# A change to a kernel

A Trainium2 kernel in Tile for eight cores. Each change is traced through the code before it is run; then its result is given, and at the end why.

## The inputs

From the reference program:

~~~python
kernel_name = 'mk_flamingo_gated_d1_seqx_r8_8b3bd0'
~~~

The reference program's inputs, by name, type and shape, before any split over the cores:

~~~text
x: bfloat16 [2, 256, 256]
ctx_512: bfloat16 [2, 512, 64]
g_xattn: bfloat16 [1]
g_ffn: bfloat16 [1]
L0_xattn_Wq: bfloat16 [256, 256]
L0_xattn_Wkv_expand: bfloat16 [512, 64]
L0_xattn_Wout: bfloat16 [256, 256]
L0_ffn_router_weight: bfloat16 [64, 256]
L0_ffn_gate_up_proj: bfloat16 [64, 256, 192]
L0_ffn_down_proj: bfloat16 [64, 96, 256]
~~~

## The kernel

This version passes the check below.

~~~python
import numpy as np
import ml_dtypes
from concourse import mybir
import concourse.bass as bass
BF = mybir.dt.bfloat16
F32 = mybir.dt.float32
F16 = mybir.dt.float16
ACT = mybir.ActivationFunctionType
ALU = mybir.AluOpType
AX = mybir.AxisListType
GROUPS = [list(range(8))]
NEG = -1.0e30
def input_shard_spec():
    core = ("core_a", "core_b", "hbm")
    return {
        "x": ("core_a", ("core_b", "hbm"), None),
        "ctx_512": ("core_a", None, None),
        "L0_ffn_gate_up_proj": (core, None, None),
        "L0_ffn_down_proj": (core, None, None),
    }
SELM, THR, HM, T1 = 0, 128, 144, 148
SEL, ESEL, TRI, LOW, PERM, T2 = 0, 32, 160, 224, 288, 352
def _tables():
    p = np.arange(128)
    row = np.arange(64)
    tok = 4 * (row % 16) + row // 16
    a = np.zeros((128, T1), ml_dtypes.bfloat16)
    a[:, SELM : SELM + 128] = (p[None, :] % 32) == (p[:, None] % 32)
    thr = np.zeros((128, 2, 4), np.float32)
    for half in range(2):
        for b in range(4):
            thr[:, half, b] = 64 * b + tok[32 * half + p % 32]
    a[:, THR:HM] = thr.reshape(128, 8).view(ml_dtypes.bfloat16)
    a[:, HM:T1] = 0.25 * (((p[:, None] // 16) % 4) == np.arange(4)[None, :])
    b = np.zeros((128, T2), ml_dtypes.bfloat16)
    b[:, SEL : SEL + 32] = (p[:, None] % 32) == np.arange(32)[None, :]
    b[:, ESEL : ESEL + 128] = p[:, None] == (p // 16)[None, :]
    b[0:64, TRI : TRI + 64] = tok[:, None] <= tok[None, :]
    core = np.arange(8)
    b[:, LOW : LOW + 64] = -1.0 * (core[None, :] < core[:, None]).reshape(1, 64)
    b[0:64, PERM : PERM + 64] = row[:, None] == tok[None, :]
    return a, b
def kernel(tc, ins, outs):
    nc = tc.nc
    out = outs[0]
    x, ctx = ins["x"], ins["ctx_512"]
    wq, wkv, wo = ins["L0_xattn_Wq"], ins["L0_xattn_Wkv_expand"], ins["L0_xattn_Wout"]
    wr, wgu, wd = ins["L0_ffn_router_weight"], ins["L0_ffn_gate_up_proj"], ins["L0_ffn_down_proj"]
    t1, t2 = _tables()
    tab1_d = nc.inline_tensor(t1, name="tab1")
    tab2_d = nc.inline_tensor(t2, name="tab2")
    with (
        tc.sbuf_pool(name="sb", bufs=1) as sb,
        tc.psum_pool(name="ps", bufs=1) as ps,
        tc.manual_schedule(),
    ):
        def S(shape, dt, name):
            return sb.tile(shape, dt, name=name)
        def P(name, shape, dt, bank):
            return ps.tile(shape, dt, name=name, tag=f"bank{bank}", bufs=1)
        xh = [S([128, 8, 2, 32], BF, f"xh{h}") for h in range(2)]
        tots = S([64, 8, 1], F32, "tots")
        wv = S([8, 8, 64], BF, "wv")
        yr = S([128, 4, 9, 32], BF, "yr")
        fin = [S([128, 8, 32], BF, f"fin{t}") for t in range(4)]
        shared = [a[:] for a in xh] + [tots[:], wv[:], yr[:]] + [a[:] for a in fin]
        with tc.collective(replica_groups=GROUPS, shared_outs=shared, sems=14) as cc:
            def send(i, dst, src, **pattern):
                inc = cc.remote_dma_broadcast_einops(dst, src, remote_sem=cc.sems[i], **pattern)
                cc.wait_inc(cc.sems[i], inc, acquire=[dst])
            wm = S([128, 512], BF, "wm")
            nc.vector.memset(wm[:], 0.0)
            def warm(dst, n=1, start=False):
                for _ in range(n):
                    nc.tensor.matmul(dst, wm[:, 0:128], wm[:, 0 : dst.shape[-1]], start=start, stop=True, skip_group_check=True)
            x_s = S([64, 256], BF, "x_s")
            nc.sync.dma_start(out=x_s[:], in_=x[0, :, :])
            tab1 = S([128, T1], BF, "tab1_s")
            nc.scalar.dma_start(out=tab1[:], in_=tab1_d[:, :])
            wkv_s = S([128, 4, 64], BF, "wkv_s")
            nc.sync.dma_start(out=wkv_s[:], in_=wkv[:, :].rearrange("(t p) i -> p t i", p=128))
            wq_s = S([128, 2, 256], BF, "wq_s")
            nc.scalar.dma_start(out=wq_s[:], in_=wq[:, :].rearrange("(t p) i -> p t i", p=128))
            ctx_s = S([128, 2, 64], BF, "ctx_s")
            nc.sync.dma_start(out=ctx_s[:], in_=ctx[0, 0:256, :].rearrange("(t p) l -> p t l", p=128))
            gx_s = S([128, 2], BF, "gx_s")
            nc.sync.dma_start(out=gx_s[:, 0:1], in_=ins["g_xattn"][:].partition_broadcast(128))
            nc.sync.dma_start(out=gx_s[:, 1:2], in_=ins["g_ffn"][:].partition_broadcast(128))
            wo_s = S([128, 2, 256], BF, "wo_s")
            nc.sync.dma_start(out=wo_s[:], in_=wo[:, :].rearrange("(t p) i -> p t i", p=128))
            tab2 = S([128, T2], BF, "tab2_s")
            nc.sync.dma_start(out=tab2[:], in_=tab2_d[:, :])
            wr_s = S([64, 256], BF, "wr_s")
            nc.sync.dma_start(out=wr_s[:], in_=wr[:, :])
            wgu_s = S([128, 2, 2, 768], BF, "wgu_s")
            for k in range(2):
                for gu in range(2):
                    nc.sync.dma_start(
                        out=wgu_s[:, k, gu].rearrange("p (e i) -> p e i", e=8),
                        in_=wgu[:, k * 128 : (k + 1) * 128, gu * 96 : gu * 96 + 96].rearrange("e p i -> p e i"),
                    )
            wd_s = S([128, 6, 256], BF, "wd_s")
            nc.sync.dma_start(out=wd_s[:], in_=wd[:, :, :].rearrange("e i h -> (e i) h").rearrange("(p t) h -> p t h", p=128))
            ident = S([128, 128], BF, "ident")
            one = S([128, 128], BF, "one")
            nc.gpsimd.memset(one[:], 1.0)
            nc.gpsimd.affine_select(
                ident[:], one[:], [[-1, 128]], ALU.is_equal, 0.0, base=0, channel_multiplier=1
            )
            ident16 = S([64, 64], F16, "ident16")
            mhalf = S([64, 1], F32, "mhalf")
            nc.gpsimd.memset(mhalf[:], -0.5)
            eps = S([64, 1], F32, "eps")
            nc.gpsimd.memset(eps[:], 1e-5)
            kio = S([128, 256], BF, "kio")
            nc.gpsimd.iota(kio[:], [[1, 256]], base=0, channel_multiplier=0, allow_small_or_imprecise_dtypes=True)
            va = S([128, 2, 4, 65], BF, "va")
            nc.gpsimd.memset(va[:, :, :, 64:65], 1.0)
            pid = nc.gpsimd.partition_id()
            thr = S([128, 2], F32, "thr")
            nc.gpsimd.tensor_copy(
                thr[:], tab1[:, THR:HM].bitcast(F32).rearrange("p (h b) -> p h b", h=2)[:, :, bass.ds(pid % 4, 1)].rearrange("p h b -> p (h b)")
            )
            st1 = S([64, 6], F32, "st1")
            nc.vector.bn_stats(st1[:], x_s[:])
            mv1 = S([64, 2], F32, "mv1")
            nc.vector.bn_aggr(mv1[:], st1[:])
            ve1 = S([64, 1], F32, "ve1")
            nc.vector.tensor_scalar(ve1[:], mv1[:, 1:2], 1e-5, None, ALU.add)
            rstd1 = S([64, 1], F32, "rstd1")
            nc.gpsimd.tensor_tensor(rstd1[:], ve1[:], mhalf[:], ALU.pow)
            nc.gpsimd.tensor_copy(ident16[:], ident[0:64, 0:64])
            m01 = S([128, 128], BF, "m01")
            nc.gpsimd.memset(m01[:], 0.0)
            wt = S([128, 128], BF, "wt")
            nc.gpsimd.memset(wt[:], 0.0)
            om = [S([128, 4, 4, 16], BF, f"om{t}") for t in range(2)]
            for t in range(2):
                nc.gpsimd.memset(om[t][:], 0.0)
            low = S([64, 8], BF, "low")
            nc.gpsimd.tensor_copy(low[:], tab2[0:64, LOW : LOW + 64].rearrange("p (c r) -> p c r", c=8)[:, bass.ds(pid, 1), :].rearrange("p c r -> p (c r)"))
            mask = S([128, 2, 256], BF, "mask")
            for half in range(2):
                nc.vector.tensor_scalar(mask[:, half, :], kio[:], thr[:, half : half + 1], NEG, ALU.is_gt, ALU.mult)
            warm(P("wm_p", [128, 512], F32, 3)[:], 6, True)
            wkT_p = P("wkT_p", [64, 256], BF, 6)
            wvT_p = P("wvT_p", [64, 256], BF, 7)
            for t in range(4):
                nc.tensor.transpose((wkT_p, wvT_p)[t // 2][:, t % 2 * 128 : t % 2 * 128 + 128], wkv_s[:, t, :], ident[:])
            wkT = S([64, 256], BF, "wkT")
            wvT = S([64, 256], BF, "wvT")
            ctxT = S([64, 256], BF, "ctxT")
            wqT = [S([128, 256], BF, f"wqT{k}") for k in range(2)]
            xn = S([64, 256], BF, "xn")
            xnT = S([128, 2, 64], BF, "xnT")
            kT = [S([128, 256], BF, f"kT{t}") for t in range(2)]
            qb = [S([128, 2, 4, 32], BF, f"qb{X}") for X in range(2)]
            nc.vector.tensor_scalar(xn[:], x_s[:], mv1[:, 0:1], rstd1[:], ALU.subtract, ALU.mult)
            nc.scalar.copy(wvT[:], wvT_p[:])
            nc.vector.tensor_copy(wkT[:], wkT_p[:])
            wqT_p = [P(f"wqT_p{k}", [128, 256], BF, (5, 2)[k]) for k in range(2)]
            ctxT_p = P("ctxT_p", [64, 256], BF, 4)
            for k in range(2):
                for t in range(2):
                    nc.tensor.transpose(
                        wqT_p[k][:, t * 128 : (t + 1) * 128], wq_s[:, t, k * 128 : (k + 1) * 128], ident[:]
                    )
                if k == 0:
                    for t in range(2):
                        nc.tensor.transpose(ctxT_p[:, t * 128 : (t + 1) * 128], ctx_s[:, t, :], ident[:])
            xnT_p = P("xnT_p", [128, 2, 64], BF, 6)
            for k in range(2):
                nc.tensor.transpose(xnT_p[:, k, :], xn[:, k * 128 : (k + 1) * 128], ident[0:64, 0:64])
            nc.vector.tensor_copy(wqT[0][:], wqT_p[0][:])
            nc.scalar.copy(ctxT[:], ctxT_p[:])
            nc.vector.tensor_copy(wqT[1][:], wqT_p[1][:])
            nc.vector.tensor_copy(
                xnT[:].rearrange("p k (t j) -> p k t j", t=4), xnT_p[:].rearrange("p k (j t) -> p k t j", t=4)
            )
            s_p = [P(f"s_p{i}", [128, 2, 256], F32, i) for i in range(4)]
            kT_p = [P(f"kT_p{t}", [128, 256], F32, (7, 4)[t]) for t in range(2)]
            for t in range(2):
                nc.tensor.matmul(kT_p[t][:], wkT[:, t * 128 : (t + 1) * 128], ctxT[:], start=True, stop=True)
            v_p = P("v_p", [128, 2, 256], F32, 6)
            for kt in range(2):
                nc.tensor.matmul(v_p[:, kt, :], ctxT[:, kt * 128 : (kt + 1) * 128], wvT[:], start=True, stop=True)
            qT_p = P("qT_p", [128, 2, 64], F32, 5)
            for t in range(2):
                for k in range(2):
                    nc.tensor.matmul(
                        qT_p[:, t, :], wqT[k][:, t * 128 : (t + 1) * 128], xnT[:, k, :], start=(k == 0), stop=(k == 1)
                    )
            for i in range(4):
                rows = slice(64 * (i % 2), 64 * (i % 2) + 32)
                nc.tensor.matmul(
                    s_p[i][:], tab1[rows, SELM : SELM + 128], mask[rows], start=True, stop=False, skip_group_check=True
                )
            nc.scalar.copy(kT[0][:], kT_p[0][:])
            for X in range(2):
                nc.vector.tensor_tensor(
                    qb[X][:],
                    qT_p[:, :, 32 * X : 32 * X + 32].unsqueeze(2).broadcast_to([128, 2, 4, 32]),
                    tab1[:, HM : HM + 4].unsqueeze(1).unsqueeze(3).broadcast_to([128, 2, 4, 32]),
                    ALU.mult,
                )
            nc.scalar.copy(kT[1][:], kT_p[1][:])
            nc.scalar.copy(va[:, :, :, 0:64], v_p[:].rearrange("p t (a c) -> p t a c", a=4))
            tg = S([128, 2], F32, "tg")
            nc.scalar.activation(tg[:], gx_s[:], ACT.Tanh)
            def scores(X, i):
                rows = slice(64 * (i % 2), 64 * (i % 2) + 64)
                nc.tensor.matmul(
                    s_p[i][:, X, :],
                    qb[X][rows, i // 2].rearrange("p a q -> p (a q)"),
                    kT[i // 2][rows, :],
                    start=False,
                    stop=(X == 1),
                    skip_group_check=True,
                )
            for i in range(4):
                scores(0, i)
            woT_p = P("woT_p", [128, 2, 256], BF, 6)
            for t in range(2):
                for o in range(2):
                    nc.tensor.transpose(
                        woT_p[:, t, o * 128 : (o + 1) * 128], wo_s[:, o, t * 128 : (t + 1) * 128], ident[:]
                    )
            wrT_p = P("wrT_p", [128, 2, 64], BF, 7)
            for k in range(2):
                nc.tensor.transpose(wrT_p[:, k, :], wr_s[:, k * 128 : (k + 1) * 128], ident[0:64, 0:64])
            woT = S([128, 2, 256], BF, "woT")
            wrT = S([128, 2, 64], F16, "wrT")
            nm = [S([128, 1], F32, f"nm{n}") for n in range(8)]
            p_s = [S([128, 256], BF, f"p_s{n}") for n in range(8)]
            pT = [S([128, 2, 2, 128], BF, f"pT{n}") for n in range(4)]
            rc = [S([128, 4], F32, f"rc{X}") for X in range(2)]
            oT = [S([128, 2, 32], BF, f"oT{X}") for X in range(2)]
            y_p, o_p, pT_ps, oT_ps = {}, {}, {}, {}
            def neg_max(n):
                nc.vector.tensor_reduce(nm[n][:], s_p[n % 4][:, n // 4, :], AX.X, ALU.max, negate=True)
            def exps(n):
                nc.scalar.activation(p_s[n][:], s_p[n % 4][:, n // 4, :], ACT.Exp, bias=nm[n][:])
            def trans(m, bank):
                pT_ps[m] = P(f"pT_p{m}", [128, 2, 2, 128], BF, bank)
                for a in range(2):
                    for kt in range(2):
                        nc.tensor.transpose(
                            pT_ps[m][:, a, kt, :], p_s[2 * m + a][:, kt * 128 : (kt + 1) * 128], ident[:]
                        )
            def values(n):
                X, i = divmod(n, 4)
                for kt in range(2):
                    nc.tensor.matmul(
                        o_p[X][:, i, :], pT[n // 2][:, n % 2, kt, :], va[:, kt, i, :], start=(kt == 0), stop=(kt == 1)
                    )
            def norm(X, a):
                rows = slice(32 * a, 32 * a + 32)
                nc.vector.tensor_tensor(
                    om[X][rows, :, a, :],
                    o_p[X][rows, :, 16 * a : 16 * a + 16],
                    rc[X][rows].unsqueeze(2).broadcast_to([32, 4, 16]),
                    ALU.mult,
                )
            def project(X, bank):
                oT_ps[X] = P(f"oT_p{X}", [128, 2, 32], F32, bank)
                for t in range(2):
                    nc.tensor.matmul(
                        oT_ps[X][:, t, :],
                        om[X][:, 2 * t : 2 * t + 2].rearrange("p i a c -> p (i a c)"),
                        tab2[:, SEL : SEL + 32],
                        start=True,
                        stop=True,
                    )
            def residual(X, bank):
                y_p[X] = P(f"y_p{X}", [128, 512], F32, bank)
                if X == 0:
                    warm(y_p[X][:, 256:512], 1, True)
                nc.tensor.matmul(
                    y_p[X][0:32, 0:256], tab2[0:64, PERM + 32 * X : PERM + 32 * X + 32], x_s[:], start=True, stop=False
                )
            def output(X):
                for t in range(2):
                    nc.tensor.matmul(y_p[X][0:32, 0:256], oT[X][:, t, :], woT[:, t, :], start=False, stop=(t == 1))
            for n in range(2):
                neg_max(n)
                exps(n)
                scores(1, n)
            nc.vector.tensor_copy(wrT[:], wrT_p[:])
            neg_max(2)
            exps(2)
            neg_max(3)
            exps(3)
            residual(0, 5)
            dummy = y_p[0][:, 256:512]
            warm(dummy, 3)
            trans(0, 7)
            scores(1, 2)
            scores(1, 3)
            neg_max(4)
            nc.vector.tensor_copy(pT[0][:], pT_ps[0][:])
            nc.scalar.activation(woT[:], woT_p[:], ACT.Copy, scale=tg[:, 0:1])
            exps(4)
            trans(1, 4)
            warm(dummy, 2)
            neg_max(5)
            nc.vector.tensor_copy(pT[1][:], pT_ps[1][:])
            exps(5)
            neg_max(6)
            exps(6)
            o_p[0] = P("o_p0", [128, 4, 65], F32, 6)
            for n in range(4):
                values(n)
            nc.vector.reciprocal(rc[0][:], o_p[0][:, :, 64])
            neg_max(7)
            exps(7)
            for a in range(4):
                norm(0, a)
            trans(2, 7)
            nc.scalar.copy(pT[2][:], pT_ps[2][:])
            project(0, 4)
            nc.vector.tensor_copy(oT[0][:], oT_ps[0][:])
            trans(3, 2)
            nc.scalar.copy(pT[3][:], pT_ps[3][:])
            residual(1, 0)
            output(0)
            dummy = P("dummy", [128, 512], F32, 3)[:]
            o_p[1] = P("o_p1", [128, 4, 65], F32, 1)
            for n in range(4, 8):
                values(n)
            mv2 = [S([32, 2], F32, f"mv2{X}") for X in range(2)]
            rstd2 = [S([32, 1], F32, f"rstd2{X}") for X in range(2)]
            hTr = S([128, 2, 64], F16, "hTr")
            yx = [y_p[X][0:32, 0:256] for X in range(2)]
            def stats(X, between=None):
                st2 = S([32, 6], F32, f"st2{X}")
                nc.vector.bn_stats(st2[:], yx[X])
                nc.vector.bn_aggr(mv2[X][:], st2[:])
                if between:
                    between()
                ve2 = S([32, 1], F32, f"ve2{X}")
                nc.vector.tensor_scalar(ve2[:], mv2[X][:, 1:2], 1e-5, None, ALU.add)
                nc.gpsimd.tensor_tensor(rstd2[X][:], ve2[:], mhalf[0:32], ALU.pow)
            def normal(X, bank):
                hi = S([32, 256], F16, f"hi{X}")
                nc.vector.tensor_scalar(hi[:], yx[X], mv2[X][:, 0:1], rstd2[X][:], ALU.subtract, ALU.mult)
                hT_p = P(f"hT_p{X}", [128, 2, 32], F16, bank)
                for k in range(2):
                    nc.tensor.transpose(hT_p[:, k, :], hi[:, k * 128 : (k + 1) * 128], ident16[0:32, 0:32])
                hT = S([128, 2, 32], BF, f"hT{X}")
                nc.vector.tensor_copy(hT[:], hT_p[:])
                send(X, xh[X][:].rearrange("p r k c -> p r (k c)"), hT[:].rearrange("p k c -> p (k c)"), repeat="R p f -> S p R f")
                nc.scalar.copy(hTr[:, :, 32 * X : 32 * X + 32], hT_p[:])
                x1b = S([32, 256], BF, f"x1b{X}")
                nc.scalar.copy(x1b[:], yx[X])
                send(
                    (2, 13)[X],
                    yr[:, 2 * X : 2 * X + 2, 8, :],
                    x1b[:],
                    rearrange="R (t j) (S f) -> S (R j) t f",
                    sizes={"t": 2, "f": 32},
                )
            stats(0, lambda: nc.vector.reciprocal(rc[1][:], o_p[1][:, :, 64]))
            for a in range(4):
                norm(1, a)
            warm(dummy, 3, True)
            project(1, 7)
            nc.scalar.copy(oT[1][:], oT_ps[1][:])
            output(1)
            normal(0, 6)
            warm(dummy, 4, True)
            stats(1)
            wb = S([128, 512], BF, "wb")
            hrs, hs = {}, {}
            gu_ps = {}
            def gate_up(n, act=True):
                hf, i = divmod(n, 6)
                gu_p = gu_ps[n] = P(f"gu_p{n}", [128, 2, 256], F32, (1, 3, 6, 5, 4, 0)[n % 6])
                for gu in range(2):
                    for k in range(2):
                        nc.tensor.matmul(
                            gu_p[:, gu, :],
                            wgu_s[:, k, gu, i::6],
                            xh[hf][:, :, k, :].rearrange("p r (t j) -> p t r j", t=2),
                            start=(k == 0),
                            stop=(k == 1),
                        )
                if act:
                    glu(n)
            def glu(n):
                gu_p = gu_ps[n]
                sg = sb.tile([128, 256], BF, name="sg", bufs=4)
                nc.scalar.activation(sg[:], gu_p[:, 0, :], ACT.Silu)
                if n % 2 == 0:
                    hrs[n // 2] = sb.tile([128, 2, 256], BF, name="hr", bufs=6)
                nc.vector.tensor_tensor(hrs[n // 2][:, n % 2, :], gu_p[:, 1, :], sg[:], ALU.mult)
            def weigh(m):
                hf = m // 3
                h = sb.tile([128, 2, 256], BF, name="h", bufs=6)
                nc.vector.tensor_tensor(
                    h[:], hrs[m][:], wb[:, 256 * hf : 256 * hf + 256].unsqueeze(1).broadcast_to([128, 2, 256]), ALU.mult
                )
                hs[m] = h
            outv = out.rearrange("b s f -> (b s) f").rearrange("(p t) f -> t p f", t=4)
            def down(t):
                hf, tt = divmod(t, 2)
                yt = P(f"yt{t}", [128, 256], F32, (2, 7, 1, 3)[t])
                for i in range(6):
                    nc.tensor.matmul(
                        yt[:],
                        hs[3 * hf + i // 2][:, i % 2, tt * 128 : (tt + 1) * 128],
                        wd_s[:, i, :],
                        start=(i == 0),
                        stop=(i == 5),
                    )
                ys = S([128, 256], BF, f"ys{t}")
                nc.scalar.copy(ys[:], yt[:])
                send(5 + t, yr[:, t, 0:8, :], ys[:], rearrange="R p (S f) -> S p R f")
            def finish(t):
                zb = S([128, 32], BF, f"zb{t}")
                with nc.allow_low_precision("output dtype"):
                    nc.vector.tensor_reduce(zb[:], yr[:, t].rearrange("p r f -> p f r"), AX.X, ALU.add)
                send(9 + t, fin[t][:], zb[:], repeat="R p f -> S p R f")
                nc.sync.dma_start(out=outv[t], in_=fin[t][:].rearrange("p r f -> p (r f)"))
            gate_up(0, False)
            normal(1, 2)
            gate_up(1, False)
            lg_p = P("lg_p", [64, 64], F32, 7)
            for k in range(2):
                nc.tensor.matmul(lg_p[:], hTr[:, k, :], wrT[:, k, :], start=(k == 0), stop=(k == 1))
            ntop = S([64, 1], F32, "ntop")
            nc.vector.tensor_reduce(ntop[:], lg_p[:], AX.X, ALU.max, negate=True)
            top = S([64, 8], F32, "top")
            nc.vector.max(top[:], lg_p[:])
            ex = S([64, 64], F32, "ex")
            nc.scalar.activation(ex[:], lg_p[:], ACT.Exp, bias=ntop[:])
            lr = S([64, 64], F32, "lr")
            nc.vector.match_replace(lr[:], top[:], lg_p[:], -3.0e38)
            nc.vector.tensor_scalar(m01[0:64, 0:64], lr[:], -1.0e38, None, ALU.is_le)
            gate_up(2, False)
            gate_up(3, False)
            cT_p = P("cT_p", [128, 64], F32, 2)
            tot = S([64, 1], F32, "tot")
            wun = S([64, 64], F32, "wun")
            ws = S([64, 1], F32, "ws")
            nc.vector.scalar_tensor_tensor(wun[:], ex[:], 1.0, m01[0:64, 0:64], ALU.mult, ALU.mult, accum_out=ws[:])
            wrc = S([64, 1], F32, "wrc")
            nc.tensor.matmul(cT_p[:], m01[:], tab2[:, TRI : TRI + 64], start=True, stop=True)
            nc.vector.tensor_copy(tot[:], cT_p[0:64, 63:64])
            send(3, tots[:], tot[:], repeat="R p f -> S p R f")
            nc.vector.reciprocal(wrc[:], ws[:])
            nc.vector.tensor_scalar(wt[0:64, 0:64], wun[:], wrc[:], tg[0:64, 1:2], ALU.mult, ALU.mult)
            gate_up(4, False)
            wT_p = P("wT_p", [128, 128], BF, 7)
            nc.tensor.transpose(wT_p[:], wt[:], ident[:])
            wT = S([64, 64], BF, "wT")
            nc.vector.tensor_copy(wT[:], wT_p[0:64, 0:64])
            gate_up(5, False)
            off = S([64, 8], F32, "off")
            noff = S([64, 1], F32, "noff")
            glu(0)
            nc.vector.scalar_tensor_tensor(
                off[:], tots[:].rearrange("p r c -> p (r c)"), 1.0, low[:], ALU.mult, ALU.mult, accum_out=noff[:]
            )
            cap = S([64, 1], F32, "cap")
            nc.vector.tensor_scalar(cap[:], noff[:], 128.5, None, ALU.add)
            wk = S([64, 64], BF, "wk")
            nc.vector.scalar_tensor_tensor(wk[:], cT_p[0:64], cap[:], wT[:], ALU.is_le, ALU.mult)
            send(4, wv[:], wk[:], rearrange="R (S a) c -> S a R c")
            for n in range(1, 6):
                glu(n)
            for n in range(6, 9):
                gate_up(n)
            wb_p = P("wb_p", [128, 512], F32, 7)
            nc.tensor.matmul(
                wb_p[:],
                tab2[0:8, ESEL : ESEL + 128],
                wv[:].rearrange("a r (t j) -> a t r j", t=4),
                start=True,
                stop=True,
            )
            nc.scalar.copy(wb[:, 0:256], wb_p[:, 0:256])
            nc.scalar.copy(wb[:, 256:512], wb_p[:, 256:512])
            for m in range(3):
                weigh(m)
            for n in range(9, 12):
                gate_up(n)
            for m in range(3, 6):
                weigh(m)
            down(0)
            down(1)
            down(2)
            finish(0)
            down(3)
            finish(1)
            finish(2)
            finish(3)
~~~

## The check

Each version is built for the chip and then run in the instruction-level simulator with its race detector on. The run must end, and the outputs must be finite and agree with the reference within bounds. A version can fail by a data race, a semaphore race, a deadlock, NaN or inf, wrong values, a read of memory that it has not written, or a refusal by the build. The simulator fills memory that was never written with NaN and refuses most reads of bytes that still belong to an earlier tile. Tile gives a tile its slot at its first write; tiles of one tag take their slots in the order in which the code first writes them, while other ready work may be reordered; a deadlock over slots is found when the kernel is built.

## Change 1, to the kernel above

~~~diff
--- before.py
+++ after.py
@@ -18,7 +18,7 @@
         "L0_ffn_gate_up_proj": (core, None, None),
         "L0_ffn_down_proj": (core, None, None),
     }
-SELM, THR, HM, T1 = 0, 128, 144, 148
+SELM, THR, HM, BLK, T1 = 0, 128, 144, 148, 152
 SEL, ESEL, TRI, LOW, PERM, T2 = 0, 32, 160, 224, 288, 352
 def _tables():
     p = np.arange(128)
@@ -31,7 +31,8 @@
         for b in range(4):
             thr[:, half, b] = 64 * b + tok[32 * half + p % 32]
     a[:, THR:HM] = thr.reshape(128, 8).view(ml_dtypes.bfloat16)
-    a[:, HM:T1] = 0.25 * (((p[:, None] // 16) % 4) == np.arange(4)[None, :])
+    a[:, HM:BLK] = 0.25 * (((p[:, None] // 16) % 4) == np.arange(4)[None, :])
+    a[:, BLK:T1] = (p[:, None] // 32) == np.arange(4)[None, :]
     b = np.zeros((128, T2), ml_dtypes.bfloat16)
     b[:, SEL : SEL + 32] = (p[:, None] % 32) == np.arange(32)[None, :]
     b[:, ESEL : ESEL + 128] = p[:, None] == (p // 16)[None, :]
@@ -135,8 +136,6 @@
             wt = S([128, 128], BF, "wt")
             nc.gpsimd.memset(wt[:], 0.0)
             om = [S([128, 4, 4, 16], BF, f"om{t}") for t in range(2)]
-            for t in range(2):
-                nc.gpsimd.memset(om[t][:], 0.0)
             low = S([64, 8], BF, "low")
             nc.gpsimd.tensor_copy(low[:], tab2[0:64, LOW : LOW + 64].rearrange("p (c r) -> p c r", c=8)[:, bass.ds(pid, 1), :].rearrange("p c r -> p (c r)"))
             mask = S([128, 2, 256], BF, "mask")
@@ -177,7 +176,28 @@
             nc.vector.tensor_copy(
                 xnT[:].rearrange("p k (t j) -> p k t j", t=4), xnT_p[:].rearrange("p k (j t) -> p k t j", t=4)
             )
-            s_p = [P(f"s_p{i}", [128, 2, 256], F32, i) for i in range(4)]
+            s_p = {}
+            def add_mask(b):
+                s_p[b] = P(f"s_p{b}", [128, 2, 256], F32, b)
+                rows = slice(32 * b, 32 * b + 32)
+                nc.tensor.matmul(
+                    s_p[b][:],
+                    tab1[rows, SELM : SELM + 128],
+                    mask[rows, b // 2, :].unsqueeze(1).broadcast_to([32, 2, 256]),
+                    start=True,
+                    stop=False,
+                    skip_group_check=True,
+                )
+            def scores(X, i):
+                rows = slice(64 * (i % 2), 64 * (i % 2) + 64)
+                nc.tensor.matmul(
+                    s_p[2 * X + i // 2][:, i % 2, :],
+                    qb[X][rows, i // 2].rearrange("p a q -> p (a q)"),
+                    kT[i // 2][rows, :],
+                    start=False,
+                    stop=(i % 2 == 1),
+                    skip_group_check=True,
+                )
             kT_p = [P(f"kT_p{t}", [128, 256], F32, (7, 4)[t]) for t in range(2)]
             for t in range(2):
                 nc.tensor.matmul(kT_p[t][:], wkT[:, t * 128 : (t + 1) * 128], ctxT[:], start=True, stop=True)
@@ -190,11 +210,14 @@
                     nc.tensor.matmul(
                         qT_p[:, t, :], wqT[k][:, t * 128 : (t + 1) * 128], xnT[:, k, :], start=(k == 0), stop=(k == 1)
                     )
-            for i in range(4):
-                rows = slice(64 * (i % 2), 64 * (i % 2) + 32)
-                nc.tensor.matmul(
-                    s_p[i][:], tab1[rows, SELM : SELM + 128], mask[rows], start=True, stop=False, skip_group_check=True
-                )
+            for b in range(3):
+                add_mask(b)
+            woT_p = P("woT_p", [128, 2, 256], BF, 3)
+            for t in range(2):
+                for o in range(2):
+                    nc.tensor.transpose(
+                        woT_p[:, t, o * 128 : (o + 1) * 128], wo_s[:, o, t * 128 : (t + 1) * 128], ident[:]
+                    )
             nc.scalar.copy(kT[0][:], kT_p[0][:])
             for X in range(2):
                 nc.vector.tensor_tensor(
@@ -204,61 +227,59 @@
                     ALU.mult,
                 )
             nc.scalar.copy(kT[1][:], kT_p[1][:])
-            nc.scalar.copy(va[:, :, :, 0:64], v_p[:].rearrange("p t (a c) -> p t a c", a=4))
             tg = S([128, 2], F32, "tg")
             nc.scalar.activation(tg[:], gx_s[:], ACT.Tanh)
-            def scores(X, i):
-                rows = slice(64 * (i % 2), 64 * (i % 2) + 64)
-                nc.tensor.matmul(
-                    s_p[i][:, X, :],
-                    qb[X][rows, i // 2].rearrange("p a q -> p (a q)"),
-                    kT[i // 2][rows, :],
-                    start=False,
-                    stop=(X == 1),
-                    skip_group_check=True,
-                )
+            nc.scalar.activation(
+                va[:, :, :, 0:64], v_p[:].rearrange("p t (a c) -> p t a c", a=4), ACT.Copy, scale=tg[:, 0:1]
+            )
+            woT = S([128, 2, 256], BF, "woT")
+            nc.scalar.copy(woT[:], woT_p[:])
             for i in range(4):
                 scores(0, i)
-            woT_p = P("woT_p", [128, 2, 256], BF, 6)
-            for t in range(2):
-                for o in range(2):
-                    nc.tensor.transpose(
-                        woT_p[:, t, o * 128 : (o + 1) * 128], wo_s[:, o, t * 128 : (t + 1) * 128], ident[:]
-                    )
             wrT_p = P("wrT_p", [128, 2, 64], BF, 7)
             for k in range(2):
                 nc.tensor.transpose(wrT_p[:, k, :], wr_s[:, k * 128 : (k + 1) * 128], ident[0:64, 0:64])
-            woT = S([128, 2, 256], BF, "woT")
             wrT = S([128, 2, 64], F16, "wrT")
             nm = [S([128, 1], F32, f"nm{n}") for n in range(8)]
             p_s = [S([128, 256], BF, f"p_s{n}") for n in range(8)]
             pT = [S([128, 2, 2, 128], BF, f"pT{n}") for n in range(4)]
             rc = [S([128, 4], F32, f"rc{X}") for X in range(2)]
+            rm = [S([128, 4, 4], F32, f"rm{X}") for X in range(2)]
             oT = [S([128, 2, 32], BF, f"oT{X}") for X in range(2)]
             y_p, o_p, pT_ps, oT_ps = {}, {}, {}, {}
-            def neg_max(n):
-                nc.vector.tensor_reduce(nm[n][:], s_p[n % 4][:, n // 4, :], AX.X, ALU.max, negate=True)
-            def exps(n):
-                nc.scalar.activation(p_s[n][:], s_p[n % 4][:, n // 4, :], ACT.Exp, bias=nm[n][:])
-            def trans(m, bank):
-                pT_ps[m] = P(f"pT_p{m}", [128, 2, 2, 128], BF, bank)
+            def neg_max(X, i):
+                n = 4 * X + i
+                nc.vector.tensor_reduce(nm[n][:], s_p[n // 2][:, n % 2, :], AX.X, ALU.max, negate=True)
+            def exps(X, i):
+                n = 4 * X + i
+                nc.scalar.activation(p_s[n][:], s_p[n // 2][:, n % 2, :], ACT.Exp, bias=nm[n][:])
+            def trans(X, m, bank):
+                pT_ps[X, m] = P(f"pT_p{X}{m}", [128, 2, 2, 128], BF, bank)
                 for a in range(2):
                     for kt in range(2):
                         nc.tensor.transpose(
-                            pT_ps[m][:, a, kt, :], p_s[2 * m + a][:, kt * 128 : (kt + 1) * 128], ident[:]
+                            pT_ps[X, m][:, a, kt, :], p_s[4 * X + m + 2 * a][:, kt * 128 : (kt + 1) * 128], ident[:]
                         )
-            def values(n):
-                X, i = divmod(n, 4)
+            def values(X, i):
                 for kt in range(2):
                     nc.tensor.matmul(
-                        o_p[X][:, i, :], pT[n // 2][:, n % 2, kt, :], va[:, kt, i, :], start=(kt == 0), stop=(kt == 1)
-                    )
-            def norm(X, a):
-                rows = slice(32 * a, 32 * a + 32)
+                        o_p[X][:, i, :],
+                        pT[2 * X + i % 2][:, i // 2, kt, :],
+                        va[:, kt, i, :],
+                        start=(kt == 0),
+                        stop=(kt == 1),
+                    )
+            def norm(X):
                 nc.vector.tensor_tensor(
-                    om[X][rows, :, a, :],
-                    o_p[X][rows, :, 16 * a : 16 * a + 16],
-                    rc[X][rows].unsqueeze(2).broadcast_to([32, 4, 16]),
+                    rm[X][:],
+                    rc[X][:].unsqueeze(2).broadcast_to([128, 4, 4]),
+                    tab1[:, BLK:T1].unsqueeze(1).broadcast_to([128, 4, 4]),
+                    ALU.mult,
+                )
+                nc.vector.tensor_tensor(
+                    om[X][:],
+                    o_p[X][:, :, 0:64].rearrange("p i (a c) -> p i a c", a=4),
+                    rm[X][:].unsqueeze(3).broadcast_to([128, 4, 4, 16]),
                     ALU.mult,
                 )
             def project(X, bank):
@@ -281,75 +302,75 @@
             def output(X):
                 for t in range(2):
                     nc.tensor.matmul(y_p[X][0:32, 0:256], oT[X][:, t, :], woT[:, t, :], start=False, stop=(t == 1))
-            for n in range(2):
-                neg_max(n)
-                exps(n)
-                scores(1, n)
+            neg_max(0, 0)
+            neg_max(0, 2)
+            exps(0, 0)
+            neg_max(0, 1)
+            exps(0, 2)
+            neg_max(0, 3)
+            exps(0, 1)
+            exps(0, 3)
             nc.vector.tensor_copy(wrT[:], wrT_p[:])
-            neg_max(2)
-            exps(2)
-            neg_max(3)
-            exps(3)
+            add_mask(3)
+            for i in range(4):
+                scores(1, i)
             residual(0, 5)
             dummy = y_p[0][:, 256:512]
-            warm(dummy, 3)
-            trans(0, 7)
-            scores(1, 2)
-            scores(1, 3)
-            neg_max(4)
-            nc.vector.tensor_copy(pT[0][:], pT_ps[0][:])
-            nc.scalar.activation(woT[:], woT_p[:], ACT.Copy, scale=tg[:, 0:1])
-            exps(4)
-            trans(1, 4)
             warm(dummy, 2)
-            neg_max(5)
-            nc.vector.tensor_copy(pT[1][:], pT_ps[1][:])
-            exps(5)
-            neg_max(6)
-            exps(6)
-            o_p[0] = P("o_p0", [128, 4, 65], F32, 6)
-            for n in range(4):
-                values(n)
+            trans(0, 0, 4)
+            neg_max(1, 0)
+            nc.vector.tensor_copy(pT[0][:], pT_ps[0, 0][:])
+            exps(1, 0)
+            o_p[0] = P("o_p0", [128, 4, 65], F32, 0)
+            trans(0, 1, 7)
+            nc.vector.tensor_copy(pT[1][:], pT_ps[0, 1][:])
+            values(0, 0)
+            values(0, 2)
+            warm(dummy, 2)
+            values(0, 1)
+            values(0, 3)
+            neg_max(1, 2)
+            exps(1, 2)
             nc.vector.reciprocal(rc[0][:], o_p[0][:, :, 64])
-            neg_max(7)
-            exps(7)
-            for a in range(4):
-                norm(0, a)
-            trans(2, 7)
-            nc.scalar.copy(pT[2][:], pT_ps[2][:])
+            norm(0)
+            trans(1, 0, 6)
             project(0, 4)
-            nc.vector.tensor_copy(oT[0][:], oT_ps[0][:])
-            trans(3, 2)
-            nc.scalar.copy(pT[3][:], pT_ps[3][:])
-            residual(1, 0)
+            nc.scalar.copy(oT[0][:], oT_ps[0][:])
+            neg_max(1, 1)
+            neg_max(1, 3)
+            exps(1, 1)
+            exps(1, 3)
+            nc.vector.tensor_copy(pT[2][:], pT_ps[1, 0][:])
             output(0)
+            scrap = S([64, 1], F32, "scrap")
+            nc.scalar.activation(scrap[:], mhalf[:], ACT.Silu)
+            trans(1, 1, 7)
+            residual(1, 2)
             dummy = P("dummy", [128, 512], F32, 3)[:]
             o_p[1] = P("o_p1", [128, 4, 65], F32, 1)
-            for n in range(4, 8):
-                values(n)
             mv2 = [S([32, 2], F32, f"mv2{X}") for X in range(2)]
+            ve2 = [S([32, 1], F32, f"ve2{X}") for X in range(2)]
             rstd2 = [S([32, 1], F32, f"rstd2{X}") for X in range(2)]
             hTr = S([128, 2, 64], F16, "hTr")
+            hi = [S([32, 256], F16, f"hi{X}") for X in range(2)]
+            hT = [S([128, 2, 32], BF, f"hT{X}") for X in range(2)]
+            hT_ps = {}
             yx = [y_p[X][0:32, 0:256] for X in range(2)]
-            def stats(X, between=None):
+            def stats(X):
                 st2 = S([32, 6], F32, f"st2{X}")
                 nc.vector.bn_stats(st2[:], yx[X])
                 nc.vector.bn_aggr(mv2[X][:], st2[:])
-                if between:
-                    between()
-                ve2 = S([32, 1], F32, f"ve2{X}")
-                nc.vector.tensor_scalar(ve2[:], mv2[X][:, 1:2], 1e-5, None, ALU.add)
-                nc.gpsimd.tensor_tensor(rstd2[X][:], ve2[:], mhalf[0:32], ALU.pow)
+                nc.vector.tensor_scalar(ve2[X][:], mv2[X][:, 1:2], 1e-5, None, ALU.add)
+                nc.gpsimd.tensor_tensor(rstd2[X][:], ve2[X][:], mhalf[0:32], ALU.pow)
             def normal(X, bank):
-                hi = S([32, 256], F16, f"hi{X}")
-                nc.vector.tensor_scalar(hi[:], yx[X], mv2[X][:, 0:1], rstd2[X][:], ALU.subtract, ALU.mult)
-                hT_p = P(f"hT_p{X}", [128, 2, 32], F16, bank)
+                nc.vector.tensor_scalar(hi[X][:], yx[X], mv2[X][:, 0:1], rstd2[X][:], ALU.subtract, ALU.mult)
+                hT_ps[X] = P(f"hT_p{X}", [128, 2, 32], F16, bank)
                 for k in range(2):
-                    nc.tensor.transpose(hT_p[:, k, :], hi[:, k * 128 : (k + 1) * 128], ident16[0:32, 0:32])
-                hT = S([128, 2, 32], BF, f"hT{X}")
-                nc.vector.tensor_copy(hT[:], hT_p[:])
-                send(X, xh[X][:].rearrange("p r k c -> p r (k c)"), hT[:].rearrange("p k c -> p (k c)"), repeat="R p f -> S p R f")
-                nc.scalar.copy(hTr[:, :, 32 * X : 32 * X + 32], hT_p[:])
+                    nc.tensor.transpose(hT_ps[X][:, k, :], hi[X][:, k * 128 : (k + 1) * 128], ident16[0:32, 0:32])
+            def spread(X):
+                nc.scalar.copy(hT[X][:], hT_ps[X][:])
+                send(X, xh[X][:].rearrange("p r k c -> p r (k c)"), hT[X][:].rearrange("p k c -> p (k c)"), repeat="R p f -> S p R f")
+                nc.scalar.copy(hTr[:, :, 32 * X : 32 * X + 32], hT_ps[X][:])
                 x1b = S([32, 256], BF, f"x1b{X}")
                 nc.scalar.copy(x1b[:], yx[X])
                 send(
@@ -359,22 +380,26 @@
                     rearrange="R (t j) (S f) -> S (R j) t f",
                     sizes={"t": 2, "f": 32},
                 )
-            stats(0, lambda: nc.vector.reciprocal(rc[1][:], o_p[1][:, :, 64]))
-            for a in range(4):
-                norm(1, a)
-            warm(dummy, 3, True)
+            stats(0)
+            nc.vector.tensor_copy(pT[3][:], pT_ps[1, 1][:])
+            for i in range(4):
+                values(1, i)
+            warm(dummy, 1, True)
+            normal(0, 6)
+            spread(0)
+            nc.vector.reciprocal(rc[1][:], o_p[1][:, :, 64])
+            norm(1)
             project(1, 7)
-            nc.scalar.copy(oT[1][:], oT_ps[1][:])
+            nc.vector.tensor_copy(oT[1][:], oT_ps[1][:])
             output(1)
-            normal(0, 6)
-            warm(dummy, 4, True)
+            warm(dummy, 2, True)
             stats(1)
             wb = S([128, 512], BF, "wb")
             hrs, hs = {}, {}
             gu_ps = {}
             def gate_up(n, act=True):
                 hf, i = divmod(n, 6)
-                gu_p = gu_ps[n] = P(f"gu_p{n}", [128, 2, 256], F32, (1, 3, 6, 5, 4, 0)[n % 6])
+                gu_p = gu_ps[n] = P(f"gu_p{n}", [128, 2, 256], F32, (0, 1, 3, 6, 4, 5)[n % 6])
                 for gu in range(2):
                     for k in range(2):
                         nc.tensor.matmul(
@@ -403,7 +428,7 @@
             outv = out.rearrange("b s f -> (b s) f").rearrange("(p t) f -> t p f", t=4)
             def down(t):
                 hf, tt = divmod(t, 2)
-                yt = P(f"yt{t}", [128, 256], F32, (2, 7, 1, 3)[t])
+                yt = P(f"yt{t}", [128, 256], F32, (2, 7, 0, 1)[t])
                 for i in range(6):
                     nc.tensor.matmul(
                         yt[:],
@@ -421,9 +446,10 @@
                     nc.vector.tensor_reduce(zb[:], yr[:, t].rearrange("p r f -> p f r"), AX.X, ALU.add)
                 send(9 + t, fin[t][:], zb[:], repeat="R p f -> S p R f")
                 nc.sync.dma_start(out=outv[t], in_=fin[t][:].rearrange("p r f -> p (r f)"))
-            gate_up(0, False)
-            normal(1, 2)
-            gate_up(1, False)
+            gate_up(0)
+            gate_up(1)
+            normal(1, 7)
+            spread(1)
             lg_p = P("lg_p", [64, 64], F32, 7)
             for k in range(2):
                 nc.tensor.matmul(lg_p[:], hTr[:, k, :], wrT[:, k, :], start=(k == 0), stop=(k == 1))
@@ -431,33 +457,37 @@
             nc.vector.tensor_reduce(ntop[:], lg_p[:], AX.X, ALU.max, negate=True)
             top = S([64, 8], F32, "top")
             nc.vector.max(top[:], lg_p[:])
+            th = S([64, 64], F32, "th")
             ex = S([64, 64], F32, "ex")
-            nc.scalar.activation(ex[:], lg_p[:], ACT.Exp, bias=ntop[:])
+            nc.vector.tensor_scalar(ntop[:], ntop[:], 0.5, None, ALU.mult)
+            nc.scalar.activation(th[:], lg_p[:], ACT.Tanh, bias=ntop[:], scale=0.5)
             lr = S([64, 64], F32, "lr")
             nc.vector.match_replace(lr[:], top[:], lg_p[:], -3.0e38)
             nc.vector.tensor_scalar(m01[0:64, 0:64], lr[:], -1.0e38, None, ALU.is_le)
-            gate_up(2, False)
-            gate_up(3, False)
+            gate_up(2)
+            gate_up(3)
             cT_p = P("cT_p", [128, 64], F32, 2)
             tot = S([64, 1], F32, "tot")
-            wun = S([64, 64], F32, "wun")
-            ws = S([64, 1], F32, "ws")
-            nc.vector.scalar_tensor_tensor(wun[:], ex[:], 1.0, m01[0:64, 0:64], ALU.mult, ALU.mult, accum_out=ws[:])
             wrc = S([64, 1], F32, "wrc")
             nc.tensor.matmul(cT_p[:], m01[:], tab2[:, TRI : TRI + 64], start=True, stop=True)
             nc.vector.tensor_copy(tot[:], cT_p[0:64, 63:64])
             send(3, tots[:], tot[:], repeat="R p f -> S p R f")
+            den = S([64, 64], F32, "den")
+            nc.vector.tensor_scalar(den[:], th[:], -1.0, 1.0, ALU.mult, ALU.add)
+            nc.vector.scalar_tensor_tensor(ex[:], th[:], 1.0, den[:], ALU.add, ALU.divide)
+            wun = S([64, 64], F32, "wun")
+            ws = S([64, 1], F32, "ws")
+            nc.vector.scalar_tensor_tensor(wun[:], ex[:], 1.0, m01[0:64, 0:64], ALU.mult, ALU.mult, accum_out=ws[:])
             nc.vector.reciprocal(wrc[:], ws[:])
             nc.vector.tensor_scalar(wt[0:64, 0:64], wun[:], wrc[:], tg[0:64, 1:2], ALU.mult, ALU.mult)
-            gate_up(4, False)
+            gate_up(4)
             wT_p = P("wT_p", [128, 128], BF, 7)
             nc.tensor.transpose(wT_p[:], wt[:], ident[:])
             wT = S([64, 64], BF, "wT")
             nc.vector.tensor_copy(wT[:], wT_p[0:64, 0:64])
-            gate_up(5, False)
+            gate_up(5)
             off = S([64, 8], F32, "off")
             noff = S([64, 1], F32, "noff")
-            glu(0)
             nc.vector.scalar_tensor_tensor(
                 off[:], tots[:].rearrange("p r c -> p (r c)"), 1.0, low[:], ALU.mult, ALU.mult, accum_out=noff[:]
             )
@@ -466,8 +496,6 @@
             wk = S([64, 64], BF, "wk")
             nc.vector.scalar_tensor_tensor(wk[:], cT_p[0:64], cap[:], wT[:], ALU.is_le, ALU.mult)
             send(4, wv[:], wk[:], rearrange="R (S a) c -> S a R c")
-            for n in range(1, 6):
-                glu(n)
             for n in range(6, 9):
                 gate_up(n)
             wb_p = P("wb_p", [128, 512], F32, 7)
~~~

### Trace

1. The diff, hunk by hunk.
- Tables: `T1` grows 148 to 152; `BLK` columns 148..151 hold `p // 32 == a`.
- The GpSimd memsets of `om[0]`, `om[1]` go.
- `s_p` becomes a dict over banks 0..3, indexed `2 * X + i // 2`; `add_mask(b)` reads rows 32b..32b+31; `scores` moves up.
- `woT_p` goes to bank 3; the tanh gate moves from `woT` to `va`.
- `neg_max`, `exps`, `values` take (X, i) and `trans` takes (X, m, bank); `norm` becomes two whole-tile Vector instructions through the new `rm`.
- The attention order changes: banks 4, 0, 7, 6, 4, 7, 2, 3, 1; `scrap` is a Silu on ScalarE.
- `normal` splits into `normal` and `spread`; gate/up banks become (0, 1, 3, 6, 4, 5) and `down` banks (2, 7, 0, 1).
- `gate_up` runs its `glu` at once; router Exp becomes Tanh plus add and divide; `wun` moves after `send(3, ...)`.

2. Tables. `thr` sits at bf16 columns 128..143, byte 256, and a row is 304 bytes, so the F32 bitcast stays aligned. The DMA writes all 152 columns before any read of `BLK`. This closes.

3. Removed `om` memsets: who writes the zeros? Formerly `norm(X, a)` wrote only partitions 32a..32a+31 of slot a. Now `om[X][:]` is written whole: element (p, i, a, c) is `o_p[p, i, 16a+c] * rm[p, i, a]`, with `rm = rc * BLK`. For p=40, a=1 gives rc and a=0, 2, 3 give zero. `o_p` columns 0..64 are all written by `values`, and `o_p` is the only PSUM input. Shapes are [128,4,4] and [128,4,4,16]. Closed by `om[X][:]` as output.

4. The gate. `va` columns 0..63 are multiplied by `tg[:, 0:1]`, while column 64 keeps the GpSimd value 1.0. The denominator is ungated, the numerator gated once, and `woT` is a plain copy. `tg` is written just before. The value is the same up to rounding.

5. Mask values. `mask[rows, b // 2, :]` takes half X = b // 2, broadcast to [32, 2, 256]. `SELM` pairs column c with row c % 32 inside any aligned block of 32, so partition c gets mask row c % 32. The old form put half X at `[:, X, :]`; the new puts two head groups of one X there. Values agree. `start=True` covers all 512 columns, so every later score adds. The start at partition 96 for b=3 is one of the allowed 0/32/64/96.

6. Row tiles and banks of the score matmuls. `rows = slice(64 * (i % 2), 64 * (i % 2) + 64)`; destination `s_p[2 * X + i // 2][:, i % 2, :]`. By hand for X=0:
- i=0: array rows 0..63, bank 0, columns 0..255, 128 partitions.
- i=1: array rows 64..127, bank 0, columns 256..511, 128 partitions.
- i=2: rows 0..63, bank 1; i=3: rows 64..127, bank 1.
X=1 repeats this on banks 2 and 3. In the old code the destination was `s_p[i][:, X, :]`, so bank 1 saw only rows 64.. (mask at 64..95, scores at 64..127) and bank 0 only rows 0..63.

Does anything hold i=1 back until i=0 has written? The two are neighbours on TensorE in `for i in range(4): scores(0, i)`. Operands `qb[0]` and `kT[0]` are ready for both. Different row groups may run concurrently, by the Trainium skill's TensorE page. Its PSUM page states that different row tiles cannot access one bank at the same time, that software must synchronise them, and that two such TensorE writes into one bank and quadrant raise the collision error; disjoint columns do not help between accesses that meet in the bank. MATMULs start and complete in order, but the start distance of neighbouring tiles is about 4 ns, so order does not separate their writes. Tile gives two TensorE instructions only queue order, which is not enough across row tiles. No semaphore stands between i=0 and i=1. The suspicion stands.

7. The same at `add_mask(3)` followed by `scores(1, 0..3)`: bank 2 gets rows 0..63 then 64..127, and bank 3 likewise. Bank 3 also gets the mask from rows 96..127 with only `scores(1, 0)` and `scores(1, 1)` between it and `scores(1, 2)` from rows 0..63. For banks 0..2 the masks are followed by the `woT_p` transposes, which use all 128 rows.

8. Bank reuse for deadlock.
- Bank 3: `wm_p`, `woT_p` (read by `nc.scalar.copy(woT...)`), `s_p3`, `dummy`, `gu_p2`. The copy precedes `add_mask(3)`.
- Bank 0: `s_p0` last read by `exps(0, 1)`, before `values(0, 0)`; then `gu_p0` after `norm(0)`.
- Bank 1: `s_p1` last read by `exps(0, 3)`, before `o_p1`; then `gu_p1` after `norm(1)`.
- Bank 2: `s_p2` last read by `exps(1, 1)`, before `residual(1, 2)`; `y_p1` last read by `x1b1`, before `cT_p`.
- Bank 4: `kT_p1`, `pT_p00`, `oT_p0`, `gu_p4`; each reader comes first.
- Bank 6: `v_p`, `pT_p10` (read by the `pT[2]` copy), `hT_p0`, `gu_p3`.
- Bank 7: `wrT_p`, `pT_p01`, `pT_p11`, `oT_p1`, `hT_p1`, `lg_p`, `wT_p`, `wb_p`, `yt1`; readers precede each successor.
- Bank 5: `qT_p`, `y_p0` (read by `x1b0`), `gu_p5`. No cycle.

9. Transpose pairing. `trans(X, m)` places `p_s[4X+m+2a]` at slot a; `values` reads `pT[2X + i%2][:, i//2]`. For i=2: m=0, a=1, `p_s[4X+2]`. For i=3: m=1, a=1. Correct.

10. Sends. Order stays 0, 2, 1, 13, 3, 4, and the indices are unchanged. `gate_up(0)` and `gate_up(1)` wait on `xh[0]`, whose send precedes them on every core; `normal(1, 7)` follows. Nothing on which `send(0)` depends comes after those waits.

11. Router. `th = tanh((l - max) / 2)` and `(1 + th) / (1 - th) = exp(l - max)`; at the maximum it is 1, and `den` runs from 1 to 2, so no zero divisor. `ntop` is halved before the activation. Whether the builder takes `ALU.divide` in `scalar_tensor_tensor` is not shown; the Vector page lists iterative divide ALU ops, and nothing shown refuses it.

12. Forecast. Step 6 is the first and strongest fault: `scores(0, 0)` and `scores(0, 1)` write bank 0 from row tiles 0 and 64 with nothing separating them, repeated in every bank. It is a PSUM bank conflict, provided the simulator's checker covers TensorE against itself. The remainder closes, with the divide operand as a smaller doubt. A bank conflict is expected.

Verdict before the run: it fails with a data race (chance of passing: 40 in 100).

### Result

The version failed with a data race.

~~~text
concourse.bass_interp.WorkerRaceCondition: Worker process crashed during simulation: 1 (exit code 1), 2 (exit code 1), 3 (exit code 1), 4 (exit code 1), 5 (exit code 1), 6 (exit code 1), 7 (exit code 1), 8 (exit code 1)
Worker 1 raised bass_rust.PsumBankConflict: PSUM bank conflict (core 0): PE WRITE(s_p0_234) and the earlier PE WRITE(s_p0_234) both use PSUM bank 6, partitions 0-31, and nothing orders them: the earlier instruction is PE instruction #68 and engine PE is only synchronized with PE instructions through #52. PSUM collision: two Tensor Engine matmuls from different row tiles (stationary operands at SBUF partitions 0 and 64, tiling mode 64x128) write the same PSUM bank quadrant (partitions 0-127 and 0-127) without ordering. The PE array runs different row tiles of one tiling mode concurrently; on tr [cut]
Prior Instruction I-254 :  PE Matmult wait:S[Activation_88]>=3 out=[dt.float32@s_p0_234_set:[[512, 128], [1, 256]]] in=[dt.bfloat16@kT0_199_set:[[256, 64], [1, 256]], dt.bfloat16@qb0_201_set:[[256, 64], [1, 128]]] start_tensor_calc=False stop_tensor_calc=False tile_size=(64, 128) tile_position=(0, 0) ldweights=False  layer=timed_kernel
Current Instruction I-255 :  PE Matmult out=[dt.float32@s_p0_234_set+256:[[512, 128], [1, 256]]] in=[dt.bfloat16@kT0_199_set+16384:[[256, 64], [1, 256]], dt.bfloat16@qb0_201_set+16384:[[256, 64], [1, 128]]] start_tensor_calc=False stop_tensor_calc=True tile_size=(64, 128) tile_position=(64, 0) ldweights=False  update:S[PE_88]+=2 layer=timed_kernel
Prior Instruction Traceback:
File "kernel.py", line 238, in kernel
scores(0, i)
File "kernel.py", line 193, in scores
nc.tensor.matmul(
~~~

## Trying a fix

Step 6 found this fault. PE instruction #68 (I-254) is `scores(0, 0)`, tile_position (0, 0), and I-255 is `scores(0, 1)`, tile_position (64, 0); both write `s_p0_234`, in physical bank 6. The message is cut after "on tr". The repair keys the bank to i % 2, in the readers too.

~~~diff
--- before.py
+++ after.py
@@ -192,9 +192,9 @@
                 rows = slice(64 * (i % 2), 64 * (i % 2) + 64)
                 nc.tensor.matmul(
-                    s_p[2 * X + i // 2][:, i % 2, :],
+                    s_p[2 * X + i % 2][:, i // 2, :],
                     qb[X][rows, i // 2].rearrange("p a q -> p (a q)"),
                     kT[i // 2][rows, :],
                     start=False,
-                    stop=(i % 2 == 1),
+                    stop=(i // 2 == 1),
                     skip_group_check=True,
                 )
@@ -250,8 +250,8 @@
             def neg_max(X, i):
                 n = 4 * X + i
-                nc.vector.tensor_reduce(nm[n][:], s_p[n // 2][:, n % 2, :], AX.X, ALU.max, negate=True)
+                nc.vector.tensor_reduce(nm[n][:], s_p[2 * X + i % 2][:, i // 2, :], AX.X, ALU.max, negate=True)
             def exps(X, i):
                 n = 4 * X + i
-                nc.scalar.activation(p_s[n][:], s_p[n // 2][:, n % 2, :], ACT.Exp, bias=nm[n][:])
+                nc.scalar.activation(p_s[n][:], s_p[2 * X + i % 2][:, i // 2, :], ACT.Exp, bias=nm[n][:])
             def trans(X, m, bank):
                 pT_ps[X, m] = P(f"pT_p{X}{m}", [128, 2, 2, 128], BF, bank)
~~~

Head groups 0 and 2 now share a bank from rows 0 to 63, head groups 1 and 3 from rows 64 to 127, for both X. The mask is the same for both halves, so values hold. Full-height transposes stand between the first three masks and the scores; the fourth overlaps the rows of its bank's scores. Readers still precede bank successors. Remaining risks are the mask tile at row 96 and the divide, which the first fault may have hidden. Chance of passing: 82 in 100.

The patched version stopped with an error in the simulator.

~~~text
concourse.bass_interp.WorkerFailure: Worker process crashed during simulation: 1 (exit code 1), 2 (exit code 1), 3 (exit code 1), 4 (exit code 1), 5 (exit code 1), 6 (exit code 1), 7 (exit code 1), 8 (exit code 1)
Worker 1 raised NotImplementedError: DVE TensorScalarPtr wait:S[DVE_88]>=52 out=[dt.float32@ex_457_set:[[64, 64], [1, 64]]] in=[dt.float32@th_456_set:[[64, 64], [1, 64]], 1, dt.float32@den_487_set:[[64, 64], [1, 64]]] op0=AluOpType.add reverse0=False op1=AluOpType.divide reverse1=False apply_transpose=False is_tensor_scalar_addr=False is_scalar_tensor_tensor=True is_tensor_tensor_scan=False negate_second_output=False  update:S[DVE_88]++1 layer=timed_kernel: divide has no VectorE implementation on trn2 (neuron-cc rejects it); use GpSimd
(The other workers' errors are in this exception's `raised`, and on stderr.)
~~~

### A second try, on top of the first

The first fault is gone: the score matmuls run without a bank conflict, and another fault that it hid now shows. The new message names a DVE instruction that reads `th_456` and `den_487`, writes `ex_457`, and has op0 add and op1 divide; it says that divide has no VectorE implementation on trn2. That is the line `nc.vector.scalar_tensor_tensor(ex[:], th[:], 1.0, den[:], ALU.add, ALU.divide)`, which the change added to form (1 + th) / (1 - th) in place of the router's Exp. Step 11 had left this operand open. The repair is to supply the same quotient from operations that VectorE has. The kernel already calls `nc.vector.reciprocal` on `ws`, so `den` is inverted in place and op1 becomes a multiply. No other printed line uses divide.

~~~diff
--- before.py
+++ after.py
@@ -475,5 +475,6 @@
             den = S([64, 64], F32, "den")
             nc.vector.tensor_scalar(den[:], th[:], -1.0, 1.0, ALU.mult, ALU.add)
-            nc.vector.scalar_tensor_tensor(ex[:], th[:], 1.0, den[:], ALU.add, ALU.divide)
+            nc.vector.reciprocal(den[:], den[:])
+            nc.vector.scalar_tensor_tensor(ex[:], th[:], 1.0, den[:], ALU.add, ALU.mult)
             wun = S([64, 64], F32, "wun")
             ws = S([64, 1], F32, "ws")
~~~

With th from -1 to 0, `den` lies between 1 and 2, so its reciprocal is finite and the product equals exp(l - max) up to rounding. The in-place write has the same shape as its input and Tile orders it between its neighbours; no tile is added. The later gate/up, `down` and `finish` code has not been shown to run yet in this version, so a further fault there remains the main risk. Chance of passing: 86 in 100.

The patched version passed the check.

The run confirms both patches together: no PSUM conflict, no refusal and values within bounds; it was not run on a chip. The patches cure both faults, and they write no extra ordering between the score matmuls: the two row tiles now write different banks. It gives up the pairing of neighbouring head groups in one bank, and takes one more Vector instruction for the router's quotient. No printed line needs a further mend. No run tested the moved `stop` flag alone.

## Why change 1 failed

By the Trainium skill's PSUM page, different row tiles may not write one bank quadrant at the same time, and software must order them. Before the change `s_p[i][:, X, :]` gave each bank one 64-row group, mask rows included. On a chip that page reports error 1004 for such writes of four or more fp32 columns, and these write 256, so harm follows there too (not run).

The second rule comes from the second message: on trn2 VectorE has no implementation of the ALU operation divide, neuron-cc rejects it, and the message points to GpSimd. The passing kernel had no divide there, since ScalarE's Exp gave the weights.

The trace in hindsight. The forecast was right, and step 6 decided it. The result settles step 12's doubt whether the checker covers TensorE against itself: it does.

The mask conflict that step 7 suspects in bank 3, rows 96 to 127 against rows 0 to 63, stays unsettled. The run stopped before it, and the mask matmul has 32 rows against 64 for the scores, while the message speaks of row tiles of one tiling mode. In the patched version that bank's scores come from rows 64 to 127, which contain the mask's rows.

Step 11 left the divide open, and step 12 called it the smaller doubt. The first try's run shows that it was a fault: the simulation started, so the check's build let it through, but the simulator then refused it. The iterative divide ALU ops that step 11 cites from the Vector page serve the reciprocal; they do not show that `ALU.divide` is available as an operand. The pass bears out step 11's algebra, with the reciprocal in place of the divide.

To carry over. When a change remaps which PSUM bank a matmul with fewer than 128 contraction rows writes, list for each bank the row tiles that write it, the mask or seeding matmul included; where different row tiles of one tiling mode write the same quadrants of a bank and may be in flight together, they need separate banks or quadrants, one row tile, or an ordering. An ALU operation new to an engine is an open fault until something shows that the engine has it.
